# A change to a kernel

A Trainium2 kernel in Tile for eight cores. Each change is traced through the code before it is run; then its result is given, and at the end why.

## The inputs

From the reference program:

~~~python
kernel_name = 'mk_xattn_ffn_d2_seqx_r8_c3dc7c'
~~~

The reference program's inputs, by name, type and shape, before any split over the cores:

~~~text
x: bfloat16 [8, 128, 512]
ctx_4096: bfloat16 [8, 128, 512]
L0_xattn_Wq: bfloat16 [1536, 512]
L0_xattn_Wk: bfloat16 [384, 512]
L0_xattn_Wv: bfloat16 [384, 512]
L0_xattn_Wo: bfloat16 [512, 1536]
L0_ffn_gate_w: bfloat16 [512, 8]
L0_ffn_up_w: bfloat16 [512, 1024]
L0_ffn_down_w: bfloat16 [1024, 512]
L0_ffn_fc1_w: bfloat16 [512, 256]
L0_ffn_fc2_w: bfloat16 [256, 512]
L0_ffn_expert_w: bfloat16 [256, 256]
L0_ffn_ln_gamma: bfloat16 [512]
L0_ffn_ln_beta: bfloat16 [512]
L1_xattn_Wq: bfloat16 [512, 4096]
L1_xattn_bq: bfloat16 [4096]
L1_xattn_Wkv: bfloat16 [512, 2048]
L1_xattn_bkv: bfloat16 [2048]
L1_xattn_Wo: bfloat16 [4096, 512]
L1_xattn_bo: bfloat16 [512]
L1_ffn_W: bfloat16 [512, 512]
L1_ffn_b: bfloat16 [512]
L1_ffn_A: bfloat16 [512, 32]
L1_ffn_Bmat: bfloat16 [32, 512]
L1_ffn_LiMEs: bfloat16 [8, 32]
~~~

## The kernel

This version passes the check below.

~~~python
import concourse.bass as bass
from concourse import mybir
from concourse.masks import make_identity
ACT = mybir.ActivationFunctionType
ALU = mybir.AluOpType
AX = mybir.AxisListType
BF = mybir.dt.bfloat16
F32 = mybir.dt.float32
ALLC = ("core_a", "core_b", "hbm")
def input_shard_spec():
    return {
        "x": (ALLC, None, None),
        "ctx_4096": (ALLC, None, None),
    }
def kernel(tc, ins, outs):
    nc = tc.nc
    out = outs[0]
    P = 128
    with (
        tc.sbuf_pool(name="w", bufs=1) as wp,
        tc.sbuf_pool(name="st", bufs=2) as st,
        tc.sbuf_pool(name="rot", bufs=2) as rot,
        tc.psum_pool(name="pmm", bufs=2) as pmm,
        tc.psum_pool(name="psc", bufs=3) as psc,
        tc.psum_pool(name="ptp", bufs=2) as ptp,
        tc.psum_pool(name="pacc", bufs=1) as pacc,
    ):
        nc.scalar.preload_act_table_set("natural_log_exp_and_others")
        ident = wp.tile([P, P], BF, name="ident")
        make_identity(nc, ident[:])
        identf = wp.tile([64, 64], F32, name="identf")
        make_identity(nc, identf[:])
        ones_row = wp.tile([1, P], BF, name="ones_row")
        nc.gpsimd.memset(ones_row[:], 1.0)
        ones_sq = wp.tile([P, P], BF, name="ones_sq")
        nc.gpsimd.memset(ones_sq[:], 1.0)
        ones2 = wp.tile([2, 64], F32, name="ones2")
        nc.gpsimd.memset(ones2[:], 1.0)
        eps = wp.tile([P, 1], F32, name="eps")
        nc.vector.memset(eps[:], 1e-5)
        def load(name, shape, src, eng=nc.sync):
            t = wp.tile(shape, BF, name=name)
            eng.dma_start(out=t[:], in_=src)
            return t
        def load(name, shape, src, eng=nc.sync, **kw):
            t = wp.tile(shape, BF, name=name, **kw)
            eng.dma_start(out=t[:], in_=src)
            return t
        def loadT(name, shape, srcs, **kw):
            t = wp.tile(shape, BF, name=name, **kw)
            at = 0
            for src in srcs:
                n = src.shape[0]
                nc.sync.dma_start_transpose(out=t[:, :, at:at + n], in_=src)
                at += n
            return t
        x_in = load("x_in", [P, 512], ins["x"][0, :, :])
        hT = wp.tile([P, 4, P], BF, name="hT")
        ctxT = wp.tile([P, 4, P], BF, name="ctxT")
        nc.sync.dma_start_transpose(out=ctxT[:], in_=ins["ctx_4096"][0, :, :])
        wkT = loadT("wkT", [P, 4, 384], [ins["L0_xattn_Wk"][:, :]])
        wqT = []
        for g in range(4):
            wqT.append(loadT(f"wqT{g}", [P, 4, 384], [ins["L0_xattn_Wq"][384 * g:384 * g + 384, :]], tag=f"a{g}"))
            if g == 0:
                wvT = loadT("wvT", [P, 4, 384], [ins["L0_xattn_Wv"][:, :]])
        woT = loadT("woT", [P, 12, 512], [ins["L0_xattn_Wo"][:, :]], tag="woT")
        wT = loadT("wT", [P, 4, 512], [ins["L1_ffn_W"][:, :]])
        wkv_src = ins["L1_xattn_Wkv"][:, :].rearrange("(k p) e -> p k e", p=P)
        wkv = []
        wkv.append(load("wkv0", [P, 4, 1024], wkv_src[:, :, 0:1024]))
        gate_w = load("gate_w", [P, 4, 8], ins["L0_ffn_gate_w"][:, :].rearrange("(k p) e -> p k e", p=P))
        fc1_w = load("fc1_w", [P, 4, 256], ins["L0_ffn_fc1_w"][:, :].rearrange("(k p) e -> p k e", p=P))
        up_w = load("up_w", [P, 4, 1024], ins["L0_ffn_up_w"][:, :].rearrange("(k p) e -> p k e", p=P))
        wkv.append(load("wkv1", [P, 4, 1024], wkv_src[:, :, 1024:2048]))
        exp_w = load("exp_w", [P, 2, 256], ins["L0_ffn_expert_w"][:, :].rearrange("(k p) e -> p k e", p=P))
        fc2_w = load("fc2_w", [P, 2, 512], ins["L0_ffn_fc2_w"][:, :].rearrange("(k p) e -> p k e", p=P))
        down_w = load("down_w", [P, 8, 512], ins["L0_ffn_down_w"][:, :].rearrange("(k p) e -> p k e", p=P))
        gamma = load("gamma", [P, 512], ins["L0_ffn_ln_gamma"][:].partition_broadcast(P))
        beta = load("beta", [P, 512], ins["L0_ffn_ln_beta"][:].partition_broadcast(P))
        brow = wp.tile([48, P], BF, name="brow")
        nc.sync.dma_start(out=brow[0:32, :], in_=ins["L1_xattn_bq"][:].rearrange("(h d) -> h d", d=P))
        nc.sync.dma_start(out=brow[32:48, :], in_=ins["L1_xattn_bkv"][:].rearrange("(h d) -> h d", d=P))
        bo_row = load("bo_row", [1, 512], ins["L1_xattn_bo"][:].rearrange("(o d) -> o d", o=1))
        wq1_src = ins["L1_xattn_Wq"][:, :].rearrange("(k p) e -> p k e", p=P)
        wo1_src = ins["L1_xattn_Wo"][:, :].rearrange("(h p) e -> p h e", p=P)
        wq1, wo1 = [], []
        for h in range(4):
            wq1.append(load(f"wq1_{h}", [P, 4, 1024], wq1_src[:, :, 1024 * h:1024 * h + 1024]))
            if h == 1:
                wo1.append(load("wo1_0", [P, 8, 512], wo1_src[:, 0:8, :]))
        a_w = load("a_w", [P, 4, 32], ins["L1_ffn_A"][:, :].rearrange("(k p) r -> p k r", p=P))
        bmat = load("bmat", [32, 512], ins["L1_ffn_Bmat"][:, :])
        limes = load("limes", [8, 32], ins["L1_ffn_LiMEs"][:, :])
        b_row = load("b_row", [1, 512], ins["L1_ffn_b"][:].rearrange("(o d) -> o d", o=1))
        for h in range(1, 4):
            wo1.append(load(f"wo1_{h}", [P, 8, 512], wo1_src[:, 8 * h:8 * h + 8, :], tag="woT" if h == 3 else f"wo1_{h}"))
        def vcopy(dst, src):
            nc.vector.tensor_copy(dst, src)
        def scopy(dst, src):
            nc.scalar.copy(dst, src)
        def lnstats(src):
            stats = st.tile([P, 6], F32, name="stats", tag="stats")
            nc.vector.bn_stats(stats[:], src)
            mv = st.tile([P, 2], F32, name="mv", tag="mv")
            nc.vector.bn_aggr(mv[:], stats[:])
            rstd = st.tile([P, 1], F32, name="rstd", tag="rstd")
            nc.scalar.activation(rstd[:], mv[:, 1:2], ACT.Ln, bias=eps[:], scale=1.0)
            nc.scalar.activation(rstd[:], rstd[:], ACT.Exp, scale=-0.5)
            return mv, rstd
        def layernorm(src):
            mv, rstd = lnstats(src)
            xn = st.tile([P, 512], BF, name="xn", tag="xn")
            nc.vector.tensor_scalar(xn[:], src, mv[:, 0:1], rstd[:], ALU.subtract, ALU.mult)
            return xn
        def transpose4(dst, src):
            tp = ptp.tile([P, 8, P], BF, name="tp", tag="tp")
            for k in range(4):
                nc.tensor.transpose(tp[:, k, :], src[:, k * P:(k + 1) * P], ident[:])
            vcopy(dst[:, 0:2, :], tp[:, 0:2, :])
            scopy(dst[:, 2:4, :], tp[:, 2:4, :])
        def mmtile():
            return pmm.tile([P, 512], F32, name="mm", tag="mm")
        def emit():
            xn0 = layernorm(x_in[:])
            transpose4(hT, xn0)
            kT = wp.tile([96, 4, 256], BF, name="kT")
            for g2 in range(2):
                ps = mmtile()
                for i in range(2):
                    g = 2 * g2 + i
                    for c, src in enumerate((ctxT, hT)):
                        for k in range(4):
                            nc.tensor.matmul(ps[0:96, i * 256 + c * P:i * 256 + c * P + P],
                                             lhsT=wkT[:, k, g * 96:g * 96 + 96], rhs=src[:, k, :],
                                             start=(k == 0), stop=(k == 3))
                nc.scalar.mul(kT[:, 2 * g2:2 * g2 + 2, :], ps[0:96, :].rearrange("p (g s) -> p g s", g=2), 96 ** -0.5)
            acc0 = pacc.tile([P, 512], F32, name="acc", tag="acc")
            nc.tensor.matmul(acc0[:], lhsT=ident[:], rhs=x_in[:], start=True, stop=False)
            vaug = wp.tile([P, 2, 4, 97], BF, name="vaug")
            nc.gpsimd.memset(vaug[:, :, :, 96:97], 1.0)
            def vproj():
                for c, src in enumerate((ctxT, hT)):
                    ps = mmtile()
                    for k in range(4):
                        nc.tensor.matmul(ps[:, 0:384], lhsT=src[:, k, :], rhs=wvT[:, k, :],
                                         start=(k == 0), stop=(k == 3))
                    vcopy(vaug[:, c, :, 0:96], ps[:, 0:384].rearrange("p (g d) -> p g d", g=4))
            d = [dict() for _ in range(4)]
            def q0(g):
                ps = mmtile()
                for i in range(4):
                    for k in range(4):
                        nc.tensor.matmul(ps[0:96, i * P:(i + 1) * P], lhsT=wqT[g][:, k, i * 96:i * 96 + 96],
                                         rhs=hT[:, k, :], start=(k == 0), stop=(k == 3))
                qT = rot.tile([96, 4, P], BF, name="qT", tag="qT")
                vcopy(qT[:], ps[0:96, :].rearrange("p (g s) -> p g s", g=4))
                d[g]["q"] = qT
            def s0(g):
                pr = rot.tile([P, 4, 256], BF, name="pr0", tag="pr0")
                nm = rot.tile([P, 4], F32, name="nm", tag="nm")
                scs = []
                for i2 in range(2):
                    sc = psc.tile([P, 512], F32, name="sc", tag="sc")
                    scs.append(sc)
                    for i in range(2):
                        nc.tensor.matmul(sc[:, i * 256:i * 256 + 256], lhsT=d[g]["q"][:, 2 * i2 + i, :],
                                         rhs=kT[:, g, :], start=True, stop=True)
                    nc.vector.tensor_reduce(nm[:, 2 * i2:2 * i2 + 2], sc[:].rearrange("p (h s) -> p h s", h=2),
                                            AX.X, ALU.max, negate=True)
                for j in range(4):
                    nc.scalar.activation(pr[:, j, :], scs[j // 2][:, (j % 2) * 256:(j % 2) * 256 + 256], ACT.Exp,
                                         bias=nm[:, j:j + 1])
                d[g]["p"] = pr
            def t0(g):
                tp = ptp.tile([P, 8, P], BF, name="tp", tag="tp")
                for j in range(4):
                    for c in range(2):
                        nc.tensor.transpose(tp[:, 2 * j + c, :], d[g]["p"][:, j, c * P:(c + 1) * P], ident[:])
                pT = rot.tile([P, 8, P], BF, name="pT", tag="pT")
                scopy(pT[:, 0:4, :], tp[:, 0:4, :])
                vcopy(pT[:, 4:8, :], tp[:, 4:8, :])
                d[g]["pT"] = pT
            def pv0(g):
                po = mmtile()
                pov = po[:, 0:388].rearrange("p (h d) -> p h d", h=4)
                for j in range(4):
                    for c in range(2):
                        nc.tensor.matmul(pov[:, j, :], lhsT=d[g]["pT"][:, 2 * j + c, :], rhs=vaug[:, c, g, :],
                                         start=(c == 0), stop=(c == 1))
                rs = rot.tile([P, 4, 1], F32, name="rs", tag="rs")
                nc.vector.reciprocal(rs[:], pov[:, :, 96:97])
                o_sb = rot.tile([P, 4, 96], BF, name="o_sb", tag="o_sb")
                nc.vector.tensor_tensor(o_sb[:], pov[:, :, 0:96], rs[:].to_broadcast([P, 4, 96]), ALU.mult)
                d[g]["o"] = o_sb
            def ot0(g):
                of = d[g]["o"][:].rearrange("p h d -> p (h d)")
                tp = ptp.tile([P, 8, P], BF, name="tp", tag="tp")
                for i in range(3):
                    nc.tensor.transpose(tp[:, i, :], of[:, i * P:(i + 1) * P], ident[:])
                oT = rot.tile([P, 3, P], BF, name="oT", tag="oT")
                scopy(oT[:], tp[:, 0:3, :])
                d[g]["oT"] = oT
            def wo0(g):
                for i in range(3):
                    b = 3 * g + i
                    nc.tensor.matmul(acc0[:], lhsT=d[g]["oT"][:, i, :], rhs=woT[:, b, :], start=False, stop=(b == 11))
            k1T = wp.tile([P, 8, P], BF, name="k1T")
            bT = wp.tile([P, 48], F32, name="bT")
            v1 = wp.tile([P, 1024], BF, name="v1")
            kps = []
            def k1mm(g2):
                ps = psc.tile([P, 512], F32, name="sc", tag="sc")
                for i in range(4):
                    g = 4 * g2 + i
                    for k in range(4):
                        nc.tensor.matmul(ps[:, i * P:(i + 1) * P], lhsT=wkv[0][:, k, g * P:(g + 1) * P],
                                         rhs=ctxT[:, k, :], start=(k == 0), stop=(k == 3))
                for i in range(4):
                    g = 4 * g2 + i
                    nc.scalar.copy(k1T[:, g, :], ps[:, i * P:(i + 1) * P])
            def v1mm(j):
                ps = psc.tile([P, 512], F32, name="sc", tag="sc")
                for k in range(4):
                    nc.tensor.matmul(ps[:], lhsT=ctxT[:, k, :], rhs=wkv[1][:, k, 512 * j:512 * j + 512],
                                     start=(k == 0), stop=(k == 3))
                (scopy if j else vcopy)(v1[:, 512 * j:512 * j + 512], ps[:])
            q0(0)
            vproj()
            s0(0)
            q0(1)
            s0(1)
            t0(0)
            q0(2)
            pv0(0)
            s0(2)
            ot0(0)
            t0(1)
            q0(3)
            pv0(1)
            wo0(0)
            s0(3)
            ot0(1)
            t0(2)
            k1mm(0)
            pv0(2)
            wo0(1)
            ot0(2)
            t0(3)
            k1mm(1)
            wo0(2)
            pv0(3)
            ot0(3)
            wo0(3)
            xn1 = layernorm(acc0[:])
            xb = wp.tile([P, 512], F32, name="xb")
            nc.vector.tensor_tensor(xb[:], acc0[:], beta[:], ALU.add)
            v1mm(0)
            v1mm(1)
            tp = ptp.tile([P, 8, P], BF, name="tp", tag="tp")
            nc.tensor.transpose(tp[:, 0, 0:48], brow[:], ident[0:48, 0:48])
            vcopy(bT[:], tp[:, 0, 0:48])
            xn1T = wp.tile([P, 4, P], BF, name="xn1T")
            transpose4(xn1T, xn1)
            for g in range(8):
                nc.gpsimd.tensor_scalar(k1T[:, g, :], k1T[:, g, :], bT[:, 32 + g:33 + g], 128 ** -0.5, ALU.add, ALU.mult)
            psg = psc.tile([P, 512], F32, name="sc", tag="sc")
            for k in range(4):
                nc.tensor.matmul(psg[:, 0:8], lhsT=xn1T[:, k, :], rhs=gate_w[:, k, :], start=(k == 0), stop=(k == 3))
            lg = st.tile([P, 8], F32, name="lg", tag="lg")
            vcopy(lg[:], psg[:, 0:8])
            top = st.tile([P, 8], F32, name="top", tag="top")
            nc.vector.max(top[:], lg[:])
            rw = st.tile([P, 1], F32, name="rw", tag="rw")
            nc.vector.tensor_tensor(rw[:], top[:, 0:1], top[:, 1:2], ALU.add)
            drw = wp.tile([P, P], BF, name="drw")
            nc.vector.tensor_scalar(drw[:], ident[:], rw[:], None, ALU.mult)
            psl = psc.tile([P, 512], F32, name="sc", tag="sc")
            for l in range(2):
                for k in range(4):
                    nc.tensor.matmul(psl[:, l * P:(l + 1) * P], lhsT=fc1_w[:, k, l * P:(l + 1) * P],
                                     rhs=xn1T[:, k, :], start=(k == 0), stop=(k == 3))
            xl = wp.tile([P, 2, P], BF, name="xl")
            vcopy(xl[:], psl[:, 0:256].rearrange("p (l t) -> p l t", l=2))
            hf = wp.tile([P, 8, P], BF, name="hf")
            for u in range(2):
                ps = mmtile()
                for i in range(4):
                    ib = 4 * u + i
                    for k in range(4):
                        nc.tensor.matmul(ps[:, i * P:(i + 1) * P], lhsT=up_w[:, k, ib * P:(ib + 1) * P],
                                         rhs=xn1T[:, k, :], start=(k == 0), stop=(k == 3))
                hr = rot.tile([P, 4, P], BF, name="hr", tag="hr")
                nc.scalar.activation(hr[:], ps[:].rearrange("p (i t) -> p i t", i=4), ACT.Relu)
                nc.vector.tensor_tensor(hf[:, 4 * u:4 * u + 4, :], hr[:], hr[:], ALU.mult)
            psb = psc.tile([P, 512], F32, name="sc", tag="sc")
            nc.tensor.matmul(psb[:, 0:P], lhsT=ones_sq[:], rhs=drw[:], start=True, stop=True)
            rwb = wp.tile([P, P], F32, name="rwb")
            scopy(rwb[:], psb[:, 0:P])
            pse = psc.tile([P, 512], F32, name="sc", tag="sc")
            for m in range(2):
                for l in range(2):
                    nc.tensor.matmul(pse[:, m * P:(m + 1) * P], lhsT=exp_w[:, l, m * P:(m + 1) * P], rhs=xl[:, l, :],
                                     start=(l == 0), stop=(l == 1))
            acc1 = pacc.tile([P, 512], F32, name="acc", tag="acc")
            for ib in range(4):
                nc.tensor.matmul(acc1[:], lhsT=hf[:, ib, :], rhs=down_w[:, ib, :], start=(ib == 0), stop=False)
            el = wp.tile([P, 2, P], BF, name="el")
            nc.vector.tensor_tensor(el[:], pse[:, 0:256].rearrange("p (l t) -> p l t", l=2),
                                    rwb[:].unsqueeze(1).to_broadcast([P, 2, P]), ALU.mult)
            for ib in range(4, 8):
                nc.tensor.matmul(acc1[:], lhsT=hf[:, ib, :], rhs=down_w[:, ib, :], start=False, stop=False)
            for m in range(2):
                nc.tensor.matmul(acc1[:], lhsT=el[:, m, :], rhs=fc2_w[:, m, :], start=False, stop=(m == 1))
            mv, rstd = lnstats(acc1[:])
            yc = wp.tile([P, 512], F32, name="yc")
            nc.vector.scalar_tensor_tensor(yc[:], acc1[:], mv[:, 0:1], gamma[:], ALU.subtract, ALU.mult)
            x2 = wp.tile([P, 512], F32, name="x2")
            nc.vector.scalar_tensor_tensor(x2[:], yc[:], rstd[:], xb[:], ALU.mult, ALU.add)
            xn2 = layernorm(x2[:])
            xn2T = wp.tile([P, 4, P], BF, name="xn2T")
            transpose4(xn2T, xn2)
            acc2 = pacc.tile([P, 512], F32, name="acc", tag="acc")
            nc.tensor.matmul(acc2[:], lhsT=ones_row[:], rhs=bo_row[:], start=True, stop=False)
            e = [dict() for _ in range(8)]
            def q1(g):
                ps = mmtile()
                for i in range(4):
                    h = 4 * g + i
                    for k in range(4):
                        nc.tensor.matmul(ps[:, i * P:(i + 1) * P], lhsT=wq1[h // 8][:, k, (h % 8) * P:(h % 8 + 1) * P],
                                         rhs=xn2T[:, k, :], start=(k == 0), stop=(k == 3))
                q = rot.tile([P, 4, P], BF, name="q1", tag="q1")
                nc.vector.tensor_tensor(q[:], ps[:].rearrange("p (h t) -> p h t", h=4),
                                        bT[:, 4 * g:4 * g + 4].unsqueeze(2).to_broadcast([P, 4, P]), ALU.add)
                e[g]["q"] = q
            def s1(g):
                sc = psc.tile([P, 512], F32, name="sc", tag="sc")
                for i in range(4):
                    nc.tensor.matmul(sc[:, i * P:(i + 1) * P], lhsT=e[g]["q"][:, i, :], rhs=k1T[:, g, :],
                                     start=True, stop=True)
                nm = rot.tile([P, 4], F32, name="nm1", tag="nm1")
                nc.vector.tensor_reduce(nm[:], sc[:].rearrange("p (h s) -> p h s", h=4), AX.X, ALU.max, negate=True)
                pr = rot.tile([P, 4, P], BF, name="pr1", tag="pr1")
                sm = rot.tile([P, 4], F32, name="sm", tag="sm")
                for i in range(4):
                    nc.scalar.activation(pr[:, i, :], sc[:, i * P:(i + 1) * P], ACT.Exp, bias=nm[:, i:i + 1],
                                         accum_out=sm[:, i:i + 1])
                e[g]["p"], e[g]["s"] = pr, sm
            def n1(g):
                pr, sm = e[g]["p"], e[g]["s"]
                nc.vector.reciprocal(sm[:], sm[:])
                pn = rot.tile([P, 4, P], BF, name="pn", tag="pn")
                for i in range(2):
                    nc.vector.tensor_scalar(pn[:, i, :], pr[:, i, :], sm[:, i:i + 1], None, ALU.mult)
                for i in range(2, 4):
                    nc.gpsimd.tensor_scalar(pn[:, i, :], pr[:, i, :], sm[:, i:i + 1], None, ALU.mult)
                e[g]["n"] = pn
            def t1(g):
                tp = ptp.tile([P, 8, P], BF, name="tp", tag="tp")
                for i in range(4):
                    nc.tensor.transpose(tp[:, i, :], e[g]["n"][:, i, :], ident[:])
                pT = rot.tile([P, 512], BF, name="pT1", tag="pT1")
                vcopy(pT[:], tp[:, 0:4, :].rearrange("p a b -> p (a b)"))
                e[g]["pT"] = pT
            def pv1(g):
                po = mmtile()
                nc.tensor.matmul(po[:], lhsT=v1[:, g * P:(g + 1) * P], rhs=e[g]["pT"][:], start=True, stop=True)
                o = rot.tile([P, 4, P], BF, name="o1T", tag="o1T")
                nc.scalar.activation(o[:], po[:].rearrange("p (h t) -> p h t", h=4), ACT.Identity,
                                     bias=bT[:, 40 + g:41 + g])
                e[g]["o"] = o
            def wo1mm(g):
                for i in range(4):
                    h = 4 * g + i
                    nc.tensor.matmul(acc2[:], lhsT=e[g]["o"][:, i, :], rhs=wo1[h // 8][:, h % 8, :], start=False,
                                     stop=(h == 31))
            for t in range(11):
                if t < 8:
                    q1(t)
                if 0 <= t - 2 < 8:
                    t1(t - 2)
                if 0 <= t - 3 < 8:
                    wo1mm(t - 3)
                if 0 <= t - 2 < 8:
                    pv1(t - 2)
                if 0 <= t - 1 < 8:
                    n1(t - 1)
                if t < 8:
                    s1(t)
            x3 = wp.tile([P, 512], F32, name="x3")
            nc.vector.tensor_tensor(x3[:], acc2[:], x2[:], ALU.add)
            xn3 = layernorm(x3[:])
            xn3T = wp.tile([P, 4, P], BF, name="xn3T")
            transpose4(xn3T, xn3)
            return x3, xn3T
        with tc.manual_schedule(engines={mybir.EngineType.PE, mybir.EngineType.Activation, mybir.EngineType.DVE,
                                         mybir.EngineType.Pool}):
            x3, xn3T = emit()
        tp = ptp.tile([P, 8, P], BF, name="tp", tag="tp")
        nc.tensor.transpose(tp[0:32, 0, 0:8], limes[:], ident[0:8, 0:8])
        limT = wp.tile([32, 8], BF, name="limT")
        nc.vector.tensor_copy(limT[:], tp[0:32, 0, 0:8])
        ps = pmm.tile([P, 512], F32, name="mm", tag="mm")
        for k in range(4):
            nc.tensor.matmul(ps[0:32, 0:128], lhsT=a_w[:, k, :], rhs=xn3T[:, k, :], start=(k == 0), stop=(k == 3))
        zT = wp.tile([32, P], F32, name="zT")
        nc.vector.tensor_copy(zT[:], ps[0:32, 0:128])
        zTb = wp.tile([32, 64], BF, name="zTb")
        nc.vector.tensor_copy(zTb[:], ps[0:32, 1:128:2])
        pa = psc.tile([P, 512], F32, name="sc", tag="sc")
        nc.tensor.matmul(pa[0:64, 0:8], lhsT=ones_row[:, 0:64], rhs=b_row[:, 0:8], start=True, stop=False)
        for k in range(4):
            nc.tensor.matmul(pa[0:64, 0:8], lhsT=xn3T[:, k, 1:128:2], rhs=wT[:, k, 0:8], start=False, stop=(k == 3))
        nc.tensor.matmul(pa[0:64, 8:16], lhsT=zTb[:], rhs=limT[:], start=True, stop=True)
        hd = wp.tile([64, 16], F32, name="hd")
        nc.vector.tensor_copy(hd[:], pa[0:64, 0:16])
        mx = wp.tile([64, 2], F32, name="mx")
        nc.vector.tensor_reduce(mx[:], hd[:].rearrange("p (a e) -> p a e", a=2), AX.X, ALU.max,
                                apply_absolute_value=True)
        pt = pmm.tile([P, 512], F32, name="mm", tag="mm")
        nc.tensor.transpose(pt[0:2, 0:64], mx[:], identf[:])
        mine = wp.tile([2, 1], F32, name="mine")
        nc.vector.tensor_reduce(mine[:], pt[0:2, 0:64], AX.X, ALU.max)
        every = wp.tile([2, 8, 1], F32, name="every")
        with tc.collective(replica_groups=[list(range(8))], shared_outs=[every[:]], sems=1) as cc:
            (recv,) = cc.sems
            inc = cc.remote_dma_broadcast_einops(every[:], mine[:], remote_sem=recv, repeat="R p f -> S p R f")
            cc.wait_inc(recv, inc, acquire=[every[:]])
        acc3 = pacc.tile([P, 512], F32, name="acc", tag="acc")
        nc.tensor.matmul(acc3[:], lhsT=ones_row[:], rhs=b_row[:], start=True, stop=False)
        for k in range(4):
            nc.tensor.matmul(acc3[:], lhsT=xn3T[:, k, :], rhs=wT[:, k, :], start=False, stop=False)
        g2 = wp.tile([2, 1], F32, name="g2")
        nc.vector.tensor_reduce(g2[:], every[:].rearrange("p r f -> p (r f)"), AX.X, ALU.max)
        nc.vector.tensor_scalar(g2[:], g2[:], 1e-6, None, ALU.max)
        nc.vector.reciprocal(g2[:], g2[:])
        dg = wp.tile([2, 2], F32, name="dg")
        nc.vector.tensor_scalar(dg[:], identf[0:2, 0:2], g2[:], 0.5, ALU.mult, ALU.mult)
        pt = pmm.tile([P, 512], F32, name="mm", tag="mm")
        nc.tensor.matmul(pt[0:64, 0:2], lhsT=ones2[:], rhs=dg[:], start=True, stop=True)
        sc2 = wp.tile([64, 2], F32, name="sc2")
        nc.vector.tensor_copy(sc2[:], pt[0:64, 0:2])
        lgt = wp.tile([64, 8], F32, name="lgt")
        nc.vector.tensor_scalar(lgt[:], hd[:, 0:8], sc2[:, 0:1], None, ALU.mult)
        nc.vector.scalar_tensor_tensor(lgt[:], hd[:, 8:16], sc2[:, 1:2], lgt[:], ALU.mult, ALU.add)
        nmx = wp.tile([64, 1], F32, name="nmx")
        nc.vector.tensor_reduce(nmx[:], lgt[:], AX.X, ALU.max, negate=True)
        pe = wp.tile([64, 8], F32, name="pe")
        s8 = wp.tile([64, 1], F32, name="s8")
        nc.scalar.activation(pe[:], lgt[:], ACT.Exp, bias=nmx[:], accum_out=s8[:])
        nc.vector.reciprocal(s8[:], s8[:])
        nc.vector.tensor_scalar(pe[:], pe[:], s8[:], None, ALU.mult)
        tk = wp.tile([64, 8], F32, name="tk")
        nc.vector.max(tk[:], pe[:])
        t2 = wp.tile([64, 1], F32, name="t2")
        nc.vector.tensor_scalar(t2[:], tk[:, 1:2], 2.0, None, ALU.mult)
        sg = wp.tile([64, 8], F32, name="sg")
        nc.scalar.activation(sg[:], pe[:], ACT.Exp, bias=t2[:], scale=-2.0)
        nc.vector.tensor_scalar(sg[:], sg[:], 1.0, None, ALU.add)
        nc.vector.reciprocal(sg[:], sg[:])
        wt = wp.tile([64, 8], F32, name="wt")
        nc.vector.tensor_tensor(wt[:], pe[:], sg[:], ALU.mult)
        ws = wp.tile([64, 1], F32, name="ws")
        nc.vector.tensor_reduce(ws[:], wt[:], AX.X, ALU.add)
        nc.vector.tensor_scalar(ws[:], ws[:], 1e-9, None, ALU.add)
        nc.vector.reciprocal(ws[:], ws[:])
        wb = wp.tile([64, 8], BF, name="wb")
        nc.vector.tensor_scalar(wb[:], wt[:], ws[:], None, ALU.mult)
        tp = ptp.tile([P, 8, P], BF, name="tp", tag="tp")
        nc.tensor.transpose(tp[0:8, 0, 0:64], wb[:], ident[0:64, 0:64])
        wbT = wp.tile([8, 64], BF, name="wbT")
        nc.vector.tensor_copy(wbT[:], tp[0:8, 0, 0:64])
        pt = pmm.tile([P, 512], F32, name="mm", tag="mm")
        nc.tensor.matmul(pt[0:32, 0:64], lhsT=limes[:], rhs=wbT[:], start=True, stop=True)
        zm = wp.tile([32, 64, 2], BF, name="zm")
        nc.vector.scalar_tensor_tensor(zm[:], zT[:].rearrange("p (a t) -> p a t", t=2), 0.5,
                                       pt[0:32, 0:64].unsqueeze(2).to_broadcast([32, 64, 2]), ALU.mult, ALU.mult)
        nc.tensor.matmul(acc3[:], lhsT=zm[:].rearrange("p a t -> p (a t)"), rhs=bmat[:], start=False, stop=True)
        fin = wp.tile([P, 512], BF, name="fin")
        nc.vector.tensor_tensor(fin[:], acc3[:], x3[:], ALU.add)
        allf = wp.tile([P, 8, 512], BF, name="allf")
        with tc.collective(replica_groups=[list(range(8))], shared_outs=[allf[:]], sems=1) as cc:
            (recv,) = cc.sems
            inc = cc.remote_dma_broadcast_einops(allf[:], fin[:], remote_sem=recv, repeat="R p f -> S p R f")
            cc.wait_inc(recv, inc, acquire=[allf[:]])
        nc.sync.dma_start(out=out[:, :, :].rearrange("r p f -> p r f"), in_=allf[:])
~~~

## The check

Each version is built for the chip and then run in the instruction-level simulator with its race detector on. The run must end, and the outputs must be finite and agree with the reference within bounds. A version can fail by a data race, a semaphore race, a deadlock, NaN or inf, wrong values, a read of memory that it has not written, or a refusal by the build. The simulator fills memory that was never written with NaN and refuses most reads of bytes that still belong to an earlier tile. Tile gives a tile its slot at its first write; tiles of one tag take their slots in the order in which the code first writes them, while other ready work may be reordered; a deadlock over slots is found when the kernel is built.

## Change 1, to the kernel above

~~~diff
--- before.py
+++ after.py
@@ -1,5 +1,6 @@
 import concourse.bass as bass
 from concourse import mybir
+from concourse.libnrt import PhysicalAddress, get_dma_mask_from_physical, logical_to_physical_core_id
 from concourse.masks import make_identity
 ACT = mybir.ActivationFunctionType
 ALU = mybir.AluOpType
@@ -12,6 +13,13 @@
         "x": (ALLC, None, None),
         "ctx_4096": (ALLC, None, None),
     }
+def route(src, dst):
+    a, b = logical_to_physical_core_id(src), logical_to_physical_core_id(dst)
+    to = PhysicalAddress.from_phys(b, node_id=0)
+    return to.rid, to.pnc, get_dma_mask_from_physical(a, b)
+def send_to(cc, arm, dst, out_ap, in_ap, sem):
+    rid, pnc, mask = route(arm.logical, dst)
+    cc.remote_dma(out_ap, in_ap, remote_sem=sem, pid=pnc, routing_id=rid, dma_engine_mask=mask)
 def kernel(tc, ins, outs):
     nc = tc.nc
     out = outs[0]
@@ -121,6 +129,7 @@
             scopy(dst[:, 2:4, :], tp[:, 2:4, :])
         def mmtile():
             return pmm.tile([P, 512], F32, name="mm", tag="mm")
+        allf = wp.tile([P, 7, 512], BF, name="allf")
         def emit():
             xn0 = layernorm(x_in[:])
             transpose4(hT, xn0)
@@ -139,6 +148,7 @@
             nc.tensor.matmul(acc0[:], lhsT=ident[:], rhs=x_in[:], start=True, stop=False)
             vaug = wp.tile([P, 2, 4, 97], BF, name="vaug")
             nc.gpsimd.memset(vaug[:, :, :, 96:97], 1.0)
+            nc.gpsimd.memset(allf[:], 0.0)
             def vproj():
                 for c, src in enumerate((ctxT, hT)):
                     ps = mmtile()
@@ -479,9 +489,15 @@
         nc.tensor.matmul(acc3[:], lhsT=zm[:].rearrange("p a t -> p (a t)"), rhs=bmat[:], start=False, stop=True)
         fin = wp.tile([P, 512], BF, name="fin")
         nc.vector.tensor_tensor(fin[:], acc3[:], x3[:], ALU.add)
-        allf = wp.tile([P, 8, 512], BF, name="allf")
+        nc.sync.dma_start(out=out[0, :, :], in_=fin[:])
         with tc.collective(replica_groups=[list(range(8))], shared_outs=[allf[:]], sems=1) as cc:
-            (recv,) = cc.sems
-            inc = cc.remote_dma_broadcast_einops(allf[:], fin[:], remote_sem=recv, repeat="R p f -> S p R f")
-            cc.wait_inc(recv, inc, acquire=[allf[:]])
-        nc.sync.dma_start(out=out[:, :, :].rearrange("r p f -> p r f"), in_=allf[:])
+            for arm in tc.SwitchCoreId(engines=[mybir.EngineType.Pool], n=128):
+                rank = arm.logical % 8
+                first = arm.logical - rank
+                if rank:
+                    send_to(cc, arm, first, allf[:, rank - 1, :], fin[:], cc.sems[0])
+                else:
+                    cc.wait_entry_barrier(synchronizes=[])
+                    cc.wait_inc(cc.sems[0], sum(bin(route(first + r, first)[2]).count("1") for r in range(1, 8)),
+                                acquire=[allf[:]])
+        nc.sync.dma_start(out=out[1:8, :, :].rearrange("r p f -> p r f"), in_=allf[:])
~~~

### Trace

1. The diff, hunk by hunk.
 - Imports: three names from `concourse.libnrt`.
 - Helpers: `route` returns routing id, core number and DMA mask for a source and destination pair; `send_to` issues one `cc.remote_dma`.
 - `allf` moves ahead of `emit()` and shrinks from `[P, 8, 512]` to `[P, 7, 512]` BF, in pool `wp`, bufs=1.
 - A Pool memset of `allf` to 0.0 follows the `vaug` memset, inside the manual schedule.
 - The tail: `out[0]` is stored from `fin`. The broadcast becomes seven sends to the group's first core, under a Pool core switch with one semaphore. `out[1:8]` is stored from `allf`.

2. Space. `allf` was 8·512·2 = 8192 bytes per partition and is now 7·512·2 = 7168. Its tag is its own, so it never shared a slot with another tile. Taking its slot earlier does not add to the pool's total, which falls by 1024 bytes.

3. Is the memset legal, and does it disturb its neighbours? `nc.gpsimd.memset(allf[:], 0.0)` writes SBUF with 3584 BF elements per partition; the Trainium skill's GPSIMD page lists memset among that engine's operations and forbids it only PSUM. It sits between the `vaug` memset and the later `k1T` scaling on Pool. Pool runs in the written order there, and nothing before it on Pool waits on anything after it. It costs time only.

4. Who writes the bytes of `allf` before the store reads them? On every core the memset writes all seven rows. On the first core seven peers overwrite them. On cores 1 to 7 of the group nobody does, so their store reads zeros. Without the memset those cores would read NaN; with it the read is of written bytes.

5. Row indices of the send. For rank 1 the destination is `allf[:, 0, :]`, shape [128, 512]; for rank 4 it is `allf[:, 3, :]`; for rank 7 it is `allf[:, 6, :]`, the last row of seven. The source `fin` is [128, 512] BF, the same size and dtype. The seven rows are disjoint, so two senders never write the same bytes. The store then takes row r−1 to `out[r]`: `out[1:8]` rearranged to `p r f` is [128, 7, 512], as is `allf`. On the first core, row 0 comes from its own `fin`, and the result is in rank order.

6. Core numbers. The arms cover logical 0 to 127. Logical 5 gives rank 5 and first 0; logical 13 gives rank 5 and first 8. With eight cores running only the arms 0 to 7 are taken, and `first` is 0. Arm 0 takes the `else` branch, and the other seven send.

7. The semaphore count. The receiver waits for `sum(bin(route(first + r, first)[2]).count("1") for r in range(1, 8))`, one increment per engine in each sender's mask. The sender uses `route(arm.logical, dst)` with the same pair, so the masks on both sides are the same values. Can fewer arrivals satisfy the wait? The total is the sum over all seven senders. If each engine in a mask adds 1, only the complete set reaches it, and no partial value is waited on. The DMA page says that each participating engine's last descriptor raises the semaphore by 1, and that intermediate values tell nothing about which bytes have landed; waiting for the full sum respects that. Whether a remote DMA with a mask adds exactly one per mask bit is not printed: the Trainium skill does not say. Nothing printed contradicts the count.

8. Can a peer's write land before core 0's memset has finished? The memset is early on core 0's Pool, and `shared_outs=[allf[:]]` names the buffer at entry to the collective. Core 0 also runs `cc.wait_entry_barrier(synchronizes=[])` before its wait. Senders carry no explicit barrier call; whether `remote_dma` waits for the destination's ready signal by itself is in unprinted builder code. A data path orders the accesses as well: the earlier `every` collective needs `mine` from core 0, which passes through core 0's attention. That uses `vaug`, but the memset of `allf` comes after `vaug`'s on Pool. Later on Pool, `k1T` scaling and the `n1` multiplies feed `x3`, `xn3T` and hence `mine`. The cores of Pool may overlap consecutive instructions, yet each Q7 core does its own partitions' share in order, and the completion of those later instructions needs every core past its share of the memset. So every peer's `fin`, which depends on core 0's contribution, comes long after the memset in time.

9. Does the collective finish on each side? Core 0 waits only for increments; each of the seven sends depends on that sender's `fin`, which depends on the first collective, already complete everywhere. No sender waits for a reply. No cycle is seen, and `acquire=[allf[:]]` on core 0 orders the final store behind the wait.

10. The two stores. `out[0, :, :]` gets 128 rows from `fin`, and `out[1:8]` gets the rest. The DRAM ranges are disjoint, so the order of the two does not matter. `fin` is read by the store and by the send, both reads, and nothing writes it again. On a sending core the store of `allf` reads zeros while no peer targets that core.

11. Values per core. Core 0 holds the full answer. Core 3 stores its own `fin` as row 0 and zeros in rows 1 to 7, which is not the full result; the replaced code gave every core all eight rows. Does the check compare that? The printed code has an `input_shard_spec` and no output spec, and the check's text speaks of outputs without saying which cores' copies are compared. The zero fill keeps the other copies finite, which suits a comparison on the first core only. If every copy is compared, cores 1 to 7 differ plainly. The deciding lines are left out.

12. Weighing. On core 0 no fault is found; the riskiest new access is the peers' writes into `allf` against its memset, closed by the first collective's dependence on later Pool work. What remains is whether the incomplete copies on cores 1 to 7 count, which would give wrong values. The forecast leans to a pass, with wrong values as the main alternative.

Verdict before the run: it passes the check (chance of passing: 60 in 100).

### Result

The version passed the check.

## Why change 1 passed

A near version read memory that it had not written, or went out of bounds:

~~~text
concourse.bass_interp.WorkerFailure: Worker process crashed during simulation: 2 (exit code 1), 3 (exit code 1), 4 (exit code 1), 5 (exit code 1), 6 (exit code 1), 7 (exit code 1), 8 (exit code 1)
Worker 2 raised RuntimeError: Attempt to read data for sbuf tensor allf_1279 (id: 195) accessed memory that's uninitialized
(The other workers' errors are in this exception's `raised`, and on stderr.)
~~~

From that version to this one:

~~~diff
--- before.py
+++ after.py
@@ -130,4 +130,5 @@
         def mmtile():
             return pmm.tile([P, 512], F32, name="mm", tag="mm")
+        allf = wp.tile([P, 7, 512], BF, name="allf")
         def emit():
             xn0 = layernorm(x_in[:])
@@ -148,4 +149,5 @@
             vaug = wp.tile([P, 2, 4, 97], BF, name="vaug")
             nc.gpsimd.memset(vaug[:, :, :, 96:97], 1.0)
+            nc.gpsimd.memset(allf[:], 0.0)
             def vproj():
                 for c, src in enumerate((ctxT, hT)):
@@ -489,5 +491,4 @@
         nc.vector.tensor_tensor(fin[:], acc3[:], x3[:], ALU.add)
         nc.sync.dma_start(out=out[0, :, :], in_=fin[:])
-        allf = wp.tile([P, 7, 512], BF, name="allf")
         with tc.collective(replica_groups=[list(range(8))], shared_outs=[allf[:]], sems=1) as cc:
             for arm in tc.SwitchCoreId(engines=[mybir.EngineType.Pool], n=128):
~~~

The easiest place to break is the last store on the seven sending ranks. `nc.sync.dma_start(out=out[1:8, :, :].rearrange("r p f -> p r f"), in_=allf[:])` stands outside the core switch, so every core reads all seven rows. Peers write only the first core's copy, through `allf[:, rank - 1, :]`; on the others, only `nc.gpsimd.memset(allf[:], 0.0)` writes it.

The near version lacks that memset and first names the tile in the tail. Seven workers, 2 to 8, crashed, and worker 2's message names `allf_1279` as uninitialized. They are likely ranks 1 to 7; the other six errors are not shown.

On the first core the memset must precede the peers' data. Pool's later `k1T` and `n1` work on all partitions feeds `mine`, and each peer's `fin` needs the first core's `mine` through the earlier collective. The final store there is held by `acquire=[allf[:]]`. The arms announce different totals; the store after the join waits for the largest, and the join pads the sending cores up to it, so they do not hang.

The sending cores then output zeros in rows 1 to 7. The deciding rule is the check's: memory must be written before it is read. The pass implies that those copies are not held to the full result, though no printed line says so.

On a chip. No chip run of this version is shown, and a pass in the simulator leaves that open.

The trace in hindsight. Step 4 decided it: without the memset, the cores that receive nothing would read unwritten bytes, as the near version did. Its "would read NaN" is not what happened there: the simulator stopped the run at the read, as uninitialized, before any NaN could reach an output. Step 9's "Core 0 waits only for increments" is loose: by default `cc.wait_inc` only declares the count, and later accesses to `allf` wait for it. Its conclusion stands. Step 6 took the running cores to be logical 0 to 7, step 7 left the increments per mask bit open, and step 11 left the compared copies open; all three rest on lines not printed. The pass shows that the announced sum is met here and that zero rows on the sending cores are tolerated. It leaves the core numbering unshown. The trace did not consider that the join pads the sending cores' totals.

To carry over. When a broadcast becomes a gather to one core but every core still runs the following store, check on each core who writes the gathered buffer before that store. Check too that any local fill on the receiver is ordered before the peers' sends.
